# A change to a kernel

A Trainium2 kernel in Tile for eight cores. Each change is traced through the code before it is run; then its result is given, and at the end why.

## The inputs

From the reference program:

~~~python
kernel_name = 'mk_adaln_d1_jaxref_r8_edb1f9'
~~~

The reference program's inputs, by name, type and shape, before any split over the cores:

~~~text
L0_attn_x: bfloat16 [1, 2048, 256]
L0_attn_A_log: bfloat16 [256, 16]
L0_attn_D_param: bfloat16 [256]
L0_attn_x_proj_w: bfloat16 [160, 256]
L0_attn_dt_proj_w: bfloat16 [256, 128]
L0_attn_dt_proj_b: bfloat16 [256]
L0_ffn_gate_w: bfloat16 [704, 256]
L0_ffn_up_w: bfloat16 [704, 256]
L0_ffn_down_w: bfloat16 [256, 704]
L0_ffn_gate_s: bfloat16 [704]
L0_ffn_up_s: bfloat16 [704]
L0_ffn_down_s: bfloat16 [256]
L0_c: bfloat16 [1, 256]
L0_wmod: bfloat16 [256, 1536]
~~~

## The kernel

This version passes the check below.

~~~python
import numpy as np
import concourse.bass as bass
import concourse.tile as tile
from concourse import mybir
DT = mybir.dt
ALU = mybir.AluOpType
AF = mybir.ActivationFunctionType
AX = mybir.AxisListType
F32, BF = DT.float32, DT.bfloat16
NR = 88
EIGHT = ("core_a", "core_b", "hbm")
ALL = [list(range(8))]
def input_shard_spec():
    return {"L0_attn_x": (None, EIGHT, None), "L0_ffn_gate_w": (EIGHT, None), "L0_ffn_up_w": (EIGHT, None),
            "L0_ffn_down_w": (EIGHT, None), "L0_ffn_gate_s": (EIGHT,), "L0_ffn_up_s": (EIGHT,), "L0_ffn_down_s": (EIGHT,)}
def kernel(tc, ins, outs):
    nc = tc.nc
    V, S, P, T, Y = nc.vector, nc.scalar, nc.gpsimd, nc.tensor, nc.sync
    out = outs[0]
    x = ins["L0_attn_x"][0]
    mask_tab = nc.inline_tensor(np.tril(np.ones((8, 8), np.float32), -1), name="mask_tab")
    pid = nc.sync.partition_id()
    with tc.sbuf_pool(name="sb", bufs=1) as sb, tc.psum_pool(name="ps", bufs=1) as ps, \
            tc.tile_pool(name="dr", bufs=1, space=bass.MemoryType.DRAM) as dr:
        def t(shape, dt, name):
            return sb.tile(shape, dt, name=name)
        everyS = t([128, 8, 2], F32, "everyS")
        everyH = [t([128, 8, 16], F32, "everyH%d" % h) for h in range(2)]
        full = [t([128, 8, 256], BF, "full%d" % j) for j in range(2)]
        everyW = t([128, 8, 576], BF, "everyW")
        shared = [everyW[:], everyS[:], everyH[0][:], everyH[1][:], full[0][:], full[1][:]]
        eng = mybir.EngineType
        with tc.manual_schedule(engines={eng.PE, eng.DVE, eng.Activation, eng.Pool, eng.SP}):
            xt = t([128, 2, 256], BF, "xt")
            wmod = t([128, 2, 1536], BF, "wmod")
            ccol = t([128, 2], BF, "ccol")
            dtw = t([128, 2, 128], BF, "dtw")
            xpw = t([128, 256], BF, "xpw")
            bcw = t([32, 256], BF, "bcw")
            alog = t([128, 2, 16], BF, "alog")
            dtb = t([1, 256], BF, "dtb")
            dpar = t([128, 2], BF, "dpar")
            mask = t([128, 8], F32, "mask")
            sc = t([NR, 2], BF, "sc")
            dns = t([32, 1], BF, "dns")
            wn = t([NR, 2, 256], BF, "wn")
            dwn = t([32, 8, 96], BF, "dwn")
            wmg = t([128, 2, 128], BF, "wmg")
            sendW = t([128, 576], BF, "sendW")
            ident = t([128, 128], BF, "ident")
            zeros = t([128, 512], BF, "zeros")
            ones = t([1, 256], BF, "ones")
            mhalf = t([128, 2], F32, "mhalf")
            dumi = t([1, 1], F32, "dumi")
            dumo = t([1, 8], F32, "dumo")
            apr = [t([128, 16, 128], F32, "apr%d" % h) for h in range(2)]
            hs = [t([128, 16, 128], BF, "hs%d" % h) for h in range(2)]
            E = [t([128, 16, 130], BF, "E%d" % h) for h in range(2)]
            wa = [t([128, 16, 128], BF, "wa%d" % h) for h in range(2)]
            qq = [t([128, 16, 128], BF, "qq%d" % h) for h in range(2)]
            ae = [t([128, 16, 128], BF, "ae%d" % h) for h in range(2)]
            G = [t([128, 16, 128], BF, "G%d" % h) for h in range(2)]
            ch = [[t([128, 16, 128], BF, "ch%d%d" % (h, j)) for j in range(2)] for h in range(2)]
            ec = [[t([128, 16, 128], BF, "ec%d%d" % (h, j)) for j in range(2)] for h in range(2)]
            sendH = [t([128, 16], F32, "sendH%d" % h) for h in range(2)]
            hc = [t([128, 16], F32, "hc%d" % h) for h in range(2)]
            hw = [t([128, 16, 8], F32, "hw%d" % h) for h in range(2)]
            dH = [t([128, 16, 128], BF, "dH%d" % h) for h in range(2)]
            W = t([128, 2, 16, 8], F32, "W")
            py = [ps.tile([128, 256], F32, name="py%d" % j, tag="py%d" % j, bufs=1) for j in range(2)]
            def pa():
                return ps.tile([128, 512], F32, name="pa", tag="pa", bufs=3)
            def pb():
                return ps.tile([128, 512], F32, name="pb", tag="pb", bufs=2)
            def pm():
                return ps.tile([128, 512], F32, name="pm", tag="pm", bufs=1)
            def fl(ap):
                return ap.rearrange("p a b -> p (a b)")
            def diag(out_ap, col, n):
                P.affine_select(out=out_ap, in_=col.unsqueeze(2).to_broadcast([128, n, 128]), compare_op=ALU.is_equal,
                                fill=0.0, base=0, pattern=[[0, n], [-1, 128]], channel_multiplier=1)
            V.memset(wmg[:], 0.0)
            V.memset(dwn[:, :, 88:96], 0.0)
            wmv = ins["L0_wmod"].rearrange("(k p) n -> p k n", p=128)
            Y.dma_start(out=xt[:], in_=x.rearrange("(p two) d -> p two d", two=2))
            S.dma_start(out=dtw[:], in_=ins["L0_attn_dt_proj_w"].rearrange("(k p) r -> p k r", p=128))
            P.dma_start(out=alog[:], in_=ins["L0_attn_A_log"].rearrange("(k p) n -> p k n", p=128))
            Y.dma_start(out=ccol[:], in_=ins["L0_c"].rearrange("o (k p) -> p (o k)", p=128))
            Y.dma_start(out=xpw[:], in_=ins["L0_attn_x_proj_w"][0:128, :])
            Y.dma_start(out=wmod[:, :, 0:512], in_=wmv[:, :, 0:512])
            Y.dma_start(out=bcw[:], in_=ins["L0_attn_x_proj_w"][128:160, :])
            Y.dma_start(out=dtb[:], in_=ins["L0_attn_dt_proj_b"][:].unsqueeze(0))
            Y.dma_start(out=wmod[:, :, 512:1280], in_=wmv[:, :, 512:1280])
            Y.dma_start(out=dpar[:], in_=ins["L0_attn_D_param"].rearrange("(k p) -> p k", p=128))
            Y.dma_start(out=dns[:], in_=ins["L0_ffn_down_s"].rearrange("(p o) -> p o", o=1))
            for j, nm in enumerate(("gate", "up")):
                Y.dma_start(out=sc[:, j:j + 1], in_=ins["L0_ffn_%s_s" % nm].rearrange("(p o) -> p o", o=1))
            Y.dma_start(out=wmg[:, :, 0:32], in_=wmv[:, :, bass.ds(pid * 32 + 1280, 32)])
            Y.dma_start(out=mask[:], in_=mask_tab[bass.ds(pid, 1), :].to_broadcast([128, 8]))
            V.memset(ident[:], 0.0)
            V.memset(zeros[:], 0.0)
            V.memset(mhalf[:], -0.5)
            V.memset(dumi[:], 0.0)
            V.memset(ones[:], 1.0)
            S.activation(out=dumo[:, 0:1], in_=dumi[:], func=AF.Exp)
            P.affine_select(out=ident[:], in_=ident[:], compare_op=ALU.not_equal, fill=1.0, base=0,
                            pattern=[[-1, 128]], channel_multiplier=1)
            for h in range(2):
                P.memset(apr[h][:, :, 0:1], 0.0)
                P.memset(E[h][:, :, 0:1], 1.0)
                P.memset(ch[h][0][:, :, 0:1], 0.0)
            def warm(k):
                for _ in range(k):
                    p = pm()
                    T.matmul(p[:], zeros[:, 0:128], zeros[:], start=True, stop=True)
            for j in range(2):
                T.matmul(py[j][:], zeros[:, 0:128], zeros[:, 0:256], start=True, stop=False, skip_group_check=True)
            warm(3)
            st = t([128, 2, 6], F32, "st")
            mv = t([128, 2, 2], F32, "mv")
            ve = t([128, 2], F32, "ve")
            rs = t([128, 2], F32, "rs")
            xn = t([128, 2, 256], BF, "xn")
            sg = t([128, 2], F32, "sg")
            cs = t([128, 2], BF, "cs")
            mod = t([128, 6, 2], F32, "mod")
            Aexp = t([128, 2, 16], F32, "Aexp")
            An = t([128, 2, 16], BF, "An")
            dA = [t([128, 16, 128], BF, "dA%d" % h) for h in range(2)]
            def modul(lo, hi, c):
                p = pa()
                for m in range(lo, hi):
                    for h in range(2):
                        for k in range(2):
                            c0 = m * 256 + h * 128
                            T.matmul(p[:, m * 2 + h:m * 2 + h + 1], wmg[:, k, :] if m == 5 else wmod[:, k, c0:c0 + 128], cs[:, k:k + 1],
                                     start=(k == 0), stop=(k == 1))
                return p
            def modev(p, lo, hi, c):
                V.tensor_copy(out=mod[:, lo:hi, :].rearrange("p a b -> p (a b)"), in_=p[:, lo * 2:hi * 2])
                V.tensor_scalar(out=mod[:, c, :], in0=mod[:, c, :], scalar1=1.0, scalar2=None, op0=ALU.add)
            for j in range(2):
                V.bn_stats(out=st[:, j, :], in_=xt[:, j, :])
            for j in range(2):
                V.bn_aggr(out=mv[:, j, :], in_=st[:, j, :])
            V.tensor_scalar(out=ve[:], in0=mv[:, :, 1], scalar1=1e-5, scalar2=None, op0=ALU.add)
            P.tensor_tensor(out=rs[:], in0=ve[:], in1=mhalf[:], op=ALU.pow)
            S.activation(out=sg[:], in_=ccol[:], func=AF.Exp, scale=-1.0)
            V.tensor_scalar(out=sg[:], in0=sg[:], scalar1=1.0, scalar2=None, op0=ALU.add)
            V.reciprocal(out=sg[:], in_=sg[:])
            V.tensor_tensor(out=cs[:], in0=sg[:], in1=ccol[:], op=ALU.mult)
            for j in range(2):
                V.tensor_scalar(out=xn[:, j, :], in0=xt[:, j, :], scalar1=mv[:, j, 0:1], scalar2=rs[:, j:j + 1],
                                op0=ALU.subtract, op1=ALU.mult)
            dtwT = t([128, 256], BF, "dtwT")
            pw = ps.tile([128, 2, 128], BF, name="pw", tag="pb", bufs=2)
            for k in range(2):
                T.transpose(pw[:, k, :], dtw[:, k, :], ident[:])
            S.copy(out=dtwT[:], in_=fl(pw[:]))
            warm(1)
            S.activation(out=Aexp[:], in_=alog[:], func=AF.Exp)
            V.tensor_scalar(out=An[:], in0=Aexp[:], scalar1=-1.0, scalar2=None, op0=ALU.mult)
            diag(dA[0][:], An[:, 0, :], 16)
            w2 = t([128, 2, 256], BF, "w2")
            pq = pb()
            for k in range(2):
                T.matmul(pq[:, k * 256:(k + 1) * 256], xpw[:, k * 128:(k + 1) * 128], dtwT[:], start=True, stop=True)
            S.copy(out=fl(w2[:]), in_=pq[:])
            S.activation(out=dumo[:, 1:2], in_=Aexp[0:1, 0, 0:1], func=AF.Softplus)
            modev(modul(0, 2, 1), 0, 2, 1)
            wbc = t([128, 2, 32], BF, "wbc")
            pw2 = ps.tile([128, 2, 32], BF, name="pw2", tag="pb", bufs=2)
            for k in range(2):
                T.transpose(pw2[:, k, :], bcw[:, k * 128:(k + 1) * 128], ident[0:32, 0:32])
            dx = t([128, 2, 256], BF, "dx")
            dxt = t([128, 2, 256], BF, "dxt")
            dsum = t([128, 2, 128], BF, "dsum")
            Sb = t([128, 2, 128], BF, "Sb")
            sendS = t([128, 2], F32, "sendS")
            cbm = t([128, 16], F32, "cbm")
            cb = t([128, 1], F32, "cb")
            dcb = t([128, 128], BF, "dcb")
            dD = t([128, 2, 128], BF, "dD")
            gt = t([128, 2, 2], F32, "gt")
            gm = t([128, 2, 2], F32, "gm")
            dsf = t([32, 1], F32, "dsf")
            ddn = t([32, 32], BF, "ddn")
            z = t([128, 2, 128], BF, "z")
            dga = t([128, 2, 128], BF, "dga")
            mga = t([128, 2, 8], F32, "mga")
            dpg = t([128, 2], F32, "dpg")
            dsc = t([NR, 2, 96], BF, "dsc")
            Sm = t([128, 2, 8], F32, "Sm")
            Sp = t([128, 2, 8], F32, "Sp")
            px = ps.tile([128, 2, 256], BF, name="px", tag="pa", bufs=3)
            for j in range(2):
                for h in range(2):
                    T.transpose(px[:, h, j * 128:(j + 1) * 128], xn[:, j, h * 128:(h + 1) * 128], ident[:])
            pd = pb()
            for h in range(2):
                T.matmul(pd[:, h * 256:(h + 1) * 256], dtb[:, h * 128:(h + 1) * 128], ones[:], start=(h == 0), stop=False, skip_group_check=True)
            pmo = modul(2, 6, 4)
            hT = t([128, 2, 256], BF, "hT")
            V.tensor_scalar(out=hT[:, 0, :], in0=px[:, 0, :], scalar1=mod[:, 1, 0:1], scalar2=mod[:, 0, 0:1],
                            op0=ALU.mult, op1=ALU.add)
            V.tensor_scalar(out=hT[:, 1, :], in0=px[:, 1, :], scalar1=mod[:, 1, 1:2], scalar2=mod[:, 0, 1:2],
                            op0=ALU.mult, op1=ALU.add)
            V.tensor_copy(out=wbc[:], in_=pw2[:])
            pbt = pm()
            for j in range(2):
                for k in range(2):
                    T.matmul(pbt[:, j * 32:(j + 1) * 32], hT[:, k, j * 128:(j + 1) * 128], wbc[:, k, :],
                             start=(k == 0), stop=(k == 1))
            bct = t([128, 2, 32], BF, "bct")
            V.tensor_copy(out=fl(bct[:]), in_=pbt[:, 0:64])
            modev(pmo, 2, 6, 4)
            V.tensor_scalar(out=gt[:], in0=mod[:].rearrange("p (a three) h -> p a three h", three=3)[:, :, 2, :], scalar1=0.0, scalar2=2.0, op0=ALU.is_ge, op1=ALU.mult)
            V.scalar_tensor_tensor(out=gm[:], in0=mod[:].rearrange("p (a three) h -> p a three h", three=3)[:, :, 2, :], scalar=-1.0, in1=mod[:].rearrange("p (a three) h -> p a three h", three=3)[:, :, 2, :], op0=ALU.mult, op1=ALU.max)
            V.tensor_tensor(out=cbm[:], in0=bct[:, 0, 0:16], in1=bct[:, 0, 16:32], op=ALU.mult)
            V.tensor_scalar(out=gm[:], in0=gm[:], scalar1=0.25, scalar2=None, op0=ALU.max)
            V.tensor_reduce(out=cb[:], in_=cbm[:], op=ALU.add, axis=AX.X)
            V.scalar_tensor_tensor(out=gt[:], in0=gt[:], scalar=-1.0, in1=gm[:], op0=ALU.add, op1=ALU.mult)
            for k in range(2):
                for h in range(2):
                    T.matmul(pd[:, h * 256:(h + 1) * 256], w2[:, k, h * 128:(h + 1) * 128], hT[:, k, :], start=False, stop=(k == 1), skip_group_check=True)
            dl = t([128, 2, 256], BF, "dl")
            S.activation(out=fl(dl[:]), in_=pd[:], func=AF.Softplus)
            S.activation(out=dumo[:, 2:3], in_=dl[0:1, 0, 0:1], func=AF.Exp)
            pcc = pb()
            for k in range(2):
                T.matmul(pcc[0:16, 0:256], wbc[:, k, 16:32], hT[:, k, :], start=(k == 0), stop=(k == 1))
            cc16 = t([16, 256], BF, "cc16")
            M = [t([128, 16, 128], BF, "M%d" % j) for j in range(2)]
            for q, j in ((0, 1), (0, 0), (1, 1)):
                diag(M[j][:, q * 8:q * 8 + 8, :], bct[:, j, q * 8:q * 8 + 8], 8)
            with tc.collective(replica_groups=ALL, shared_outs=shared, sems=6) as cc:
                def bcast(i, dst, srcap, acq):
                    cc.remote_dma_broadcast_einops(dst, srcap, remote_sem=cc.sems[i], repeat="R p f -> S p R f")
                    cc.wait_inc(cc.sems[i], 16, acquire=[acq])
                def A1(g):
                    h, ns = g // 4, slice((g % 4) * 4, (g % 4) * 4 + 4)
                    pe = pa()
                    T.matmul(pe[:], dl[:, h, 128:256], fl(dA[h][:, ns, :]), start=True, stop=True)
                    S.activation(out=fl(wa[h][:, ns, :]), in_=pe[:], func=AF.Exp)
                def A2(g):
                    h, ns = g // 4, slice((g % 4) * 4, (g % 4) * 4 + 4)
                    pe = pa()
                    for n in range(4):
                        T.matmul(pe[:, n * 128:(n + 1) * 128], dA[h][:, (g % 4) * 4 + n, :], dsum[:, h, :], start=True, stop=True)
                    S.activation(out=apr[h][:, ns, 1:128], in_=pe[:].rearrange("p (n k) -> p n k", n=4)[:, :, 1:128], func=AF.Exp)
                def Q(g):
                    h, ns = g // 4, slice((g % 4) * 4, (g % 4) * 4 + 4)
                    V.tensor_tensor(out=qq[h][:, ns, :], in0=wa[h][:, ns, :],
                                    in1=dxt[:, 0:1, h * 128:(h + 1) * 128].to_broadcast([128, 4, 128]), op=ALU.mult)
                pps = {}
                def PP(g):
                    h, ns = g // 4, slice((g % 4) * 4, (g % 4) * 4 + 4)
                    pp = pps[g] = pb()
                    T.matmul(pp[:], dxt[:, 1, h * 128:(h + 1) * 128], fl(M[1][:, ns, :]), start=True, stop=False, skip_group_check=True)
                    for n in range(4):
                        m = (g % 4) * 4 + n
                        T.matmul(pp[:, n * 128:(n + 1) * 128], qq[h][:, m, :], M[0][:, m, :], start=False, stop=(n == 3), skip_group_check=True)
                def SC(g):
                    h, ns = g // 4, slice((g % 4) * 4, (g % 4) * 4 + 4)
                    V.tensor_tensor_scan(out=fl(hs[h][:, ns, :]), data0=fl(apr[h][:, ns, :]), data1=pps[g][:],
                                         initial=0.0, op0=ALU.mult, op1=ALU.add)
                def P2x(g, rhs, o):
                    pe = pa()
                    for n in range(4):
                        T.matmul(pe[:, n * 128:(n + 1) * 128], dA[g // 4][:, (g % 4) * 4 + n, :], rhs, start=True, stop=True)
                    S.activation(out=o, in_=pe[:].rearrange("p (n k) -> p n k", n=4), func=AF.Exp)
                def P2a(g):
                    h, ns = g // 4, slice((g % 4) * 4, (g % 4) * 4 + 4)
                    P2x(g, dl[:, h, 0:128], ae[h][:, ns, :])
                def P2b(g):
                    h, ns = g // 4, slice((g % 4) * 4, (g % 4) * 4 + 4)
                    P2x(g, Sb[:, h, :], E[h][:, ns, 1:129])
                def mul(e, o, a, b, n0, n1):
                    e.tensor_tensor(out=o[:, n0:n1, :], in0=a[:, n0:n1, :], in1=b[:, n0:n1, :], op=ALU.mult)
                CR = t([128, 16, 256], BF, "CR")
                Co, Ce = CR[:, :, 128:256], CR[:, :, 0:128]
                def mG(e, h, n0, n1):
                    mul(e, G[h], ae[h], Ce, n0, n1)
                def mEC(e, h, j, n0, n1):
                    if j:
                        mul(e, ec[h][1], E[h][:, :, 1:129], Co, n0, n1)
                    else:
                        mul(e, ec[h][0], E[h][:, :, 0:128], G[h], n0, n1)
                def mCH(e, h, j, n0, n1):
                    if j:
                        mul(e, ch[h][1], hs[h], Co, n0, n1)
                    else:
                        mul(e, ch[h][0][:, :, 1:128], hs[h][:, :, 0:127], G[h][:, :, 1:128], n0, n1)
                def carry(h):
                    V.tensor_tensor(out=hw[h][:], in0=W[:, h], in1=everyH[h][:].rearrange("p j n -> p n j"), op=ALU.mult)
                    V.tensor_reduce(out=hc[h][:], in_=hw[h][:], op=ALU.add, axis=AX.X)
                V.tensor_copy(out=cc16[:], in_=pcc[0:16, 0:256])
                cdr = dr.tile([16, 256], BF, name="cdr")
                Y.dma_start(out=cdr[:], in_=cc16[:])
                Y.dma_start(out=CR[:], in_=cdr[:].unsqueeze(0).to_broadcast([128, 16, 256]))
                for j, nm in enumerate(("gate", "up")):
                    Y.dma_start(out=wn[:, j, :], in_=ins["L0_ffn_%s_w" % nm][:, :])
                Y.dma_start(out=dwn[:, :, 0:88], in_=ins["L0_ffn_down_w"].rearrange("p (r c) -> p r c", r=8))
                V.tensor_tensor(out=dx[:], in0=dl[:], in1=hT[:], op=ALU.mult)
                V.tensor_tensor(out=dsum[:], in0=dl[:, :, 0:128], in1=dl[:, :, 128:256], op=ALU.add)
                def SB(h):
                    V.tensor_tensor_scan(out=Sb[:, h, :], data0=dsum[:, h, :], data1=zeros[:, 0:128], initial=0.0, op0=ALU.add, op1=ALU.add)
                SB(0)
                A1(0)
                pdx = ps.tile([128, 2, 256], BF, name="pdx", tag="pm", bufs=1)
                for j in range(2):
                    for h in range(2):
                        T.transpose(pdx[:, j, h * 128:(h + 1) * 128], dx[:, h, j * 128:(j + 1) * 128], ident[:])
                V.tensor_copy(out=dxt[:], in_=pdx[:])
                SB(1)
                V.tensor_copy(out=sendS[:], in_=Sb[:, :, 127])
                bcast(0, everyS[:], sendS[:], everyS[:])
                diag(M[0][:, 8:16, :], bct[:, 0, 8:16], 8)
                diag(dA[1][:], An[:, 1, :], 16)
                A2(0)
                A1(1)
                A2(1)
                A1(2)
                Q(0)
                V.tensor_tensor(out=dsf[:], in0=gt[0:32, 1, 0:1], in1=dns[:], op=ALU.mult)
                for j in range(2):
                    V.tensor_scalar(out=dsc[:, j, :], in0=ident[0:NR, 0:96], scalar1=sc[:, j:j + 1], scalar2=None, op0=ALU.mult)
                V.tensor_scalar(out=ddn[:], in0=ident[0:32, 0:32], scalar1=dsf[:], scalar2=None, op0=ALU.mult)
                V.tensor_tensor(out=dpg[:], in0=gt[:, 0, :], in1=dpar[:], op=ALU.mult)
                V.tensor_scalar(out=dcb[:], in0=ident[:], scalar1=cb[:], scalar2=None, op0=ALU.mult)
                diag(dga[:], gt[:, 0, :], 2)
                diag(dD[:], dpg[:], 2)
                Q(1)
                PP(0)
                A2(2)
                A1(3)
                SC(0)
                PP(1)
                A2(3)
                Q(2)
                SC(1)
                P2a(0)
                P2b(0)
                PP(2)
                A1(4)
                A2(4)
                Q(3)
                SC(2)
                P2a(1)
                PP(3)
                P2b(1)
                V.tensor_tensor(out=Sm[:], in0=everyS[:].rearrange("p j h -> p h j"), in1=mask[:].unsqueeze(1).to_broadcast([128, 2, 8]), op=ALU.mult)
                for h in range(2):
                    V.tensor_scalar(out=mga[:, h, :], in0=mask[:], scalar1=gt[:, 0, h:h + 1], scalar2=None, op0=ALU.mult)
                    V.tensor_tensor_scan(out=Sp[:, h, :], data0=Sm[:, h, :], data1=zeros[:, 0:8], initial=0.0, op0=ALU.add, op1=ALU.add)
                Q(4)
                for h in range(2):
                    V.tensor_scalar(out=Sp[:, h, :], in0=Sp[:, h, :], scalar1=-1.0, scalar2=Sp[:, h, 7:8], op0=ALU.mult, op1=ALU.add)
                for h in range(2):
                    P.tensor_tensor(out=W[:, h], in0=An[:, h, :].unsqueeze(2).to_broadcast([128, 16, 8]),
                                    in1=Sp[:, h, :].unsqueeze(1).to_broadcast([128, 16, 8]), op=ALU.mult)
                mG(P, 0, 0, 4)
                SC(3)
                V.tensor_copy(out=sendH[0][:], in_=hs[0][:, :, 127])
                bcast(1, everyH[0][:], sendH[0][:], everyH[0][:])
                mG(P, 0, 4, 8)
                A1(5)
                A2(5)
                PP(4)
                P2a(2)
                P2b(2)
                S.activation(out=W[:], in_=W[:], func=AF.Exp)
                for h in range(2):
                    P.tensor_tensor(out=W[:, h], in0=W[:, h], in1=mga[:, h:h + 1, :].to_broadcast([128, 16, 8]), op=ALU.mult)
                mG(P, 0, 8, 12)
                Q(5)
                SC(4)
                A1(6)
                PP(5)
                A2(6)
                P2a(3)
                P2b(3)
                mG(P, 0, 12, 16)
                mEC(P, 0, 1, 0, 8)
                Q(6)
                SC(5)
                PP(6)
                A1(7)
                A2(7)
                P2a(4)
                P2b(4)
                pw3 = pm()
                for j in range(2):
                    for k in range(2):
                        c0 = (j * 2 + k) * 96
                        T.matmul(pw3[:, c0:c0 + 96], wn[:, j, k * 128:(k + 1) * 128], dsc[:, j, :], start=True, stop=True)
                svw = sendW[:].rearrange("p (c q) -> p c q", c=16)
                S.copy(out=svw[:, :, 0:24].rearrange("p c (jk a) -> p jk c a", a=6), in_=pw3[:, 0:384].rearrange("p (jk c a) -> p jk c a", jk=4, c=16))
                pw4 = pm()
                for a in range(6):
                    T.matmul(pw4[:, a * 32:a * 32 + 32], fl(dwn[:])[:, a::6], ddn[:], start=True, stop=True)
                S.copy(out=svw[:, :, 24:36].rearrange("p c (a e) -> p a c e", a=6), in_=pw4[:, 0:192].rearrange("p (a c e) -> p a c e", a=6, c=16))
                Q(7)
                SC(6)
                PP(7)
                carry(0)
                SC(7)
                V.tensor_copy(out=sendH[1][:], in_=hs[1][:, :, 127])
                bcast(2, everyH[1][:], sendH[1][:], everyH[1][:])
                bcast(5, everyW[:], sendW[:], everyW[:])
                diag(dH[0][:], hc[0][:], 16)
                mEC(P, 0, 1, 8, 16)
                pz = pm()
                for h in range(2):
                    T.matmul(pz[:, h * 128:(h + 1) * 128], dxt[:, 0, h * 128:(h + 1) * 128], dcb[:], start=True, stop=True)
                P2a(5)
                P2b(5)
                P2a(6)
                P2b(6)
                S.copy(out=fl(z[:]), in_=pz[:, 0:256])
                P2a(7)
                P2b(7)
                for j in range(2):
                    for h in range(2):
                        T.matmul(py[j][:, h * 128:(h + 1) * 128], hT[:, h, j * 128:(j + 1) * 128], dD[:, h, :], start=False, stop=False, skip_group_check=True)
                for h in range(2):
                    T.matmul(py[0][:, h * 128:(h + 1) * 128], z[:, h, :], dga[:, h, :], start=False, stop=False, skip_group_check=True)
                for j in range(2):
                    T.matmul(py[j][:], ident[:], xt[:, j, :], start=False, stop=False, skip_group_check=True)
                def ysum(h, j, a, rhs, last=False):
                    for n in range(16):
                        T.matmul(py[j][:, h * 128:(h + 1) * 128], a[:, n, :], rhs[:, h, :] if rhs is dga else rhs[:, n, :], start=False,
                                 stop=(last and n == 15), skip_group_check=True)
                mCH(V, 1, 1, 0, 16)
                mCH(V, 0, 1, 0, 16)
                ysum(1, 1, ch[1][1], dga)
                mEC(V, 1, 1, 0, 16)
                ysum(0, 1, ch[0][1], dga)
                carry(1)
                diag(dH[1][:, 8:16, :], hc[1][:, 8:16], 8)
                for n in range(8):
                    if n < 4:
                        V.tensor_scalar(out=dH[1][:, n, :], in0=ident[:], scalar1=hc[1][:, n:n + 1], scalar2=None, op0=ALU.mult)
                    else:
                        S.activation(out=dH[1][:, n, :], in_=ident[:], func=AF.Copy, scale=hc[1][:, n:n + 1])
                mCH(V, 0, 0, 0, 16)
                ysum(0, 1, ec[0][1], dH[0])
                mG(P, 1, 0, 4)
                mG(P, 1, 4, 8)
                ysum(1, 1, ec[1][1], dH[1], True)
                S.activation(out=dumo[:, 3:4], in_=dH[1][0:1, 7, 0:1], func=AF.Silu)
                mEC(V, 0, 0, 0, 16)
                ysum(0, 0, ch[0][0], dga)
                x1 = t([128, 2, 256], F32, "x1")
                st2 = t([128, 2, 6], F32, "st2")
                mv2 = t([128, 2, 2], F32, "mv2")
                rs2 = t([128, 2], F32, "rs2")
                xn2 = [[t([128, 128], BF, "xn2%d%d" % (j, h)) for h in range(2)] for j in range(2)]
                h2 = [[t([128, 128], BF, "h2%d%d" % (j, h)) for h in range(2)] for j in range(2)]
                sil = t([128, 2, 6, 128], BF, "sil")
                hd = t([128, 2, 6, 128], BF, "hd")
                res = t([128, 2, 256], BF, "res")
                ov = out[0].rearrange("(r p two) d -> p r two d", r=8, two=2)
                def x1stat(j):
                    V.bn_stats(out=st2[:, j, :], in_=py[j][:])
                    V.bn_aggr(out=mv2[:, j, :], in_=st2[:, j, :])
                    V.tensor_scalar(out=rs2[:, j:j + 1], in0=mv2[:, j, 1:2], scalar1=1e-5, scalar2=None, op0=ALU.add)
                    P.tensor_tensor(out=rs2[:, j:j + 1], in0=rs2[:, j:j + 1], in1=mhalf[:, 0:1], op=ALU.pow)
                def xnorm(j):
                    for h in range(2):
                        V.tensor_scalar(out=xn2[j][h][:], in0=py[j][:, h * 128:(h + 1) * 128], scalar1=mv2[:, j, 0:1], scalar2=rs2[:, j:j + 1],
                                        op0=ALU.subtract, op1=ALU.mult)
                    pt = [ps.tile([128, 128], BF, name="pt%d" % h, tag=tg, bufs=b) for h, (tg, b) in enumerate((("pb", 2), ("pm", 1)))]
                    for h in range(2):
                        T.transpose(pt[h][:], xn2[j][h][:], ident[:])
                    S.activation(out=h2[j][0][:], in_=pt[0][:], func=AF.Identity, scale=mod[:, 4, 0:1], bias=mod[:, 3, 0:1])
                    V.tensor_scalar(out=h2[j][1][:], in0=pt[1][:], scalar1=mod[:, 4, 1:2], scalar2=mod[:, 3, 1:2],
                                    op0=ALU.mult, op1=ALU.add)
                def x1copy(j):
                    S.copy(out=x1[:, j, :], in_=py[j][:])
                pgs = {}
                def GU(j, a):
                    pg = pgs[j, a] = pa()
                    for g_, nm in enumerate(("gate", "up")):
                        for it in range(a, a + 2):
                            c0 = (g_ * 2 + it - a) * 128
                            for k in range(2):
                                T.matmul(pg[:, c0:c0 + 128], fl(everyW[:])[:, (g_ * 2 + k) * 6 + it::36], h2[j][k][:], start=(k == 0), stop=(k == 1))
                    S.activation(out=fl(sil[:, j, a:a + 2, :]), in_=pg[:, 0:256], func=AF.Silu)
                def HD(j, a):
                    V.tensor_tensor(out=fl(hd[:, j, a:a + 2, :]), in0=fl(sil[:, j, a:a + 2, :]), in1=pgs[j, a][:, 256:512], op=ALU.mult)
                pos = {}
                def DN(j, a, b):
                    if a == 0:
                        pos[j] = pb()
                    for it in range(a, b):
                        T.matmul(pos[j][:, 0:256].rearrange("p (rc e) -> p rc e", e=2), hd[:, j, it, :],
                                 everyW[:].rearrange("p r (c q) -> p (r c) q", q=36)[:, :, 24 + it * 2:26 + it * 2], start=(it == 0), stop=(it == 5))
                def FIN(j):
                    V.tensor_tensor(out=res[:, j, :], in0=pos[j][:, 0:256], in1=x1[:, j, :], op=ALU.add)
                    bcast(4 - j, full[j][:], res[:, j, :], full[j][:])
                    Y.dma_start(out=ov[:, :, j, :], in_=full[j][:])
                x1stat(1)
                mG(V, 1, 12, 16)
                mG(P, 1, 8, 12)
                ysum(0, 0, ec[0][0], dH[0])
                xnorm(1)
                mCH(V, 1, 0, 0, 16)
                GU(1, 0)
                x1copy(1)
                GU(1, 2)
                GU(1, 4)
                ysum(1, 0, ch[1][0], dga)
                HD(1, 0)
                HD(1, 2)
                mEC(V, 1, 0, 0, 16)
                ysum(1, 0, ec[1][0], dH[1], True)
                HD(1, 4)
                DN(1, 0, 6)
                x1stat(0)
                FIN(1)
                xnorm(0)
                x1copy(0)
                GU(0, 0)
                GU(0, 2)
                GU(0, 4)
                HD(0, 0)
                HD(0, 2)
                DN(0, 0, 4)
                HD(0, 4)
                DN(0, 4, 6)
                FIN(0)
~~~

## The check

Each version is built for the chip and then run in the instruction-level simulator with its race detector on. The run must end, and the outputs must be finite and agree with the reference within bounds. A version can fail by a data race, a semaphore race, a deadlock, NaN or inf, wrong values, a read of memory that it has not written, or a refusal by the build. The simulator fills memory that was never written with NaN and refuses most reads of bytes that still belong to an earlier tile. Tile gives a tile its slot at its first write; tiles of one tag take their slots in the order in which the code first writes them, while other ready work may be reordered; a deadlock over slots is found when the kernel is built.

## Change 1, to the kernel above

~~~diff
--- before.py
+++ after.py
@@ -109,10 +109,10 @@
                 P.memset(apr[h][:, :, 0:1], 0.0)
                 P.memset(E[h][:, :, 0:1], 1.0)
                 P.memset(ch[h][0][:, :, 0:1], 0.0)
-            def warm(k):
+            def warm(k, n=512):
                 for _ in range(k):
                     p = pm()
-                    T.matmul(p[:], zeros[:, 0:128], zeros[:], start=True, stop=True)
+                    T.matmul(p[:, 0:n], zeros[:, 0:128], zeros[:, 0:n], start=True, stop=True)
             for j in range(2):
                 T.matmul(py[j][:], zeros[:, 0:128], zeros[:, 0:256], start=True, stop=False, skip_group_check=True)
             warm(3)
@@ -124,11 +124,9 @@
             sg = t([128, 2], F32, "sg")
             cs = t([128, 2], BF, "cs")
             mod = t([128, 6, 2], F32, "mod")
-            Aexp = t([128, 2, 16], F32, "Aexp")
-            An = t([128, 2, 16], BF, "An")
+            Ap = t([128, 2, 16], BF, "Ap")
             dA = [t([128, 16, 128], BF, "dA%d" % h) for h in range(2)]
-            def modul(lo, hi, c):
-                p = pa()
+            def modul(lo, hi, p):
                 for m in range(lo, hi):
                     for h in range(2):
                         for k in range(2):
@@ -158,16 +156,18 @@
                 T.transpose(pw[:, k, :], dtw[:, k, :], ident[:])
             S.copy(out=dtwT[:], in_=fl(pw[:]))
             warm(1)
-            S.activation(out=Aexp[:], in_=alog[:], func=AF.Exp)
-            V.tensor_scalar(out=An[:], in0=Aexp[:], scalar1=-1.0, scalar2=None, op0=ALU.mult)
-            diag(dA[0][:], An[:, 0, :], 16)
+            warm(1, 192)
+            S.activation(out=Ap[:], in_=alog[:], func=AF.Exp)
+            diag(dA[0][:], Ap[:, 0, :], 16)
+            diag(dA[1][:, 0:4, :], Ap[:, 1, 0:4], 4)
             w2 = t([128, 2, 256], BF, "w2")
             pq = pb()
             for k in range(2):
                 T.matmul(pq[:, k * 256:(k + 1) * 256], xpw[:, k * 128:(k + 1) * 128], dtwT[:], start=True, stop=True)
             S.copy(out=fl(w2[:]), in_=pq[:])
-            S.activation(out=dumo[:, 1:2], in_=Aexp[0:1, 0, 0:1], func=AF.Softplus)
-            modev(modul(0, 2, 1), 0, 2, 1)
+            S.activation(out=dumo[:, 1:2], in_=Ap[0:1, 0, 0:1], func=AF.Softplus)
+            warm(1, 96)
+            modev(modul(0, 2, pa()), 0, 2, 1)
             wbc = t([128, 2, 32], BF, "wbc")
             pw2 = ps.tile([128, 2, 32], BF, name="pw2", tag="pb", bufs=2)
             for k in range(2):
@@ -199,39 +199,34 @@
             pd = pb()
             for h in range(2):
                 T.matmul(pd[:, h * 256:(h + 1) * 256], dtb[:, h * 128:(h + 1) * 128], ones[:], start=(h == 0), stop=False, skip_group_check=True)
-            pmo = modul(2, 6, 4)
+            warm(3)
             hT = t([128, 2, 256], BF, "hT")
             V.tensor_scalar(out=hT[:, 0, :], in0=px[:, 0, :], scalar1=mod[:, 1, 0:1], scalar2=mod[:, 0, 0:1],
                             op0=ALU.mult, op1=ALU.add)
             V.tensor_scalar(out=hT[:, 1, :], in0=px[:, 1, :], scalar1=mod[:, 1, 1:2], scalar2=mod[:, 0, 1:2],
                             op0=ALU.mult, op1=ALU.add)
             V.tensor_copy(out=wbc[:], in_=pw2[:])
+            for j in range(2):
+                V.tensor_scalar(out=dsc[:, j, :], in0=ident[0:NR, 0:96], scalar1=sc[:, j:j + 1], scalar2=None, op0=ALU.mult)
+            for k in range(2):
+                for h in range(2):
+                    T.matmul(pd[:, h * 256:(h + 1) * 256], w2[:, k, h * 128:(h + 1) * 128], hT[:, k, :], start=False, stop=(k == 1), skip_group_check=True)
             pbt = pm()
             for j in range(2):
                 for k in range(2):
                     T.matmul(pbt[:, j * 32:(j + 1) * 32], hT[:, k, j * 128:(j + 1) * 128], wbc[:, k, :],
                              start=(k == 0), stop=(k == 1))
             bct = t([128, 2, 32], BF, "bct")
+            pcc = pb()
+            for k in range(2):
+                T.matmul(pcc[0:16, 0:256], wbc[:, k, 16:32], hT[:, k, :], start=(k == 0), stop=(k == 1))
             V.tensor_copy(out=fl(bct[:]), in_=pbt[:, 0:64])
-            modev(pmo, 2, 6, 4)
-            V.tensor_scalar(out=gt[:], in0=mod[:].rearrange("p (a three) h -> p a three h", three=3)[:, :, 2, :], scalar1=0.0, scalar2=2.0, op0=ALU.is_ge, op1=ALU.mult)
-            V.scalar_tensor_tensor(out=gm[:], in0=mod[:].rearrange("p (a three) h -> p a three h", three=3)[:, :, 2, :], scalar=-1.0, in1=mod[:].rearrange("p (a three) h -> p a three h", three=3)[:, :, 2, :], op0=ALU.mult, op1=ALU.max)
-            V.tensor_tensor(out=cbm[:], in0=bct[:, 0, 0:16], in1=bct[:, 0, 16:32], op=ALU.mult)
-            V.tensor_scalar(out=gm[:], in0=gm[:], scalar1=0.25, scalar2=None, op0=ALU.max)
-            V.tensor_reduce(out=cb[:], in_=cbm[:], op=ALU.add, axis=AX.X)
-            V.scalar_tensor_tensor(out=gt[:], in0=gt[:], scalar=-1.0, in1=gm[:], op0=ALU.add, op1=ALU.mult)
-            for k in range(2):
-                for h in range(2):
-                    T.matmul(pd[:, h * 256:(h + 1) * 256], w2[:, k, h * 128:(h + 1) * 128], hT[:, k, :], start=False, stop=(k == 1), skip_group_check=True)
             dl = t([128, 2, 256], BF, "dl")
             S.activation(out=fl(dl[:]), in_=pd[:], func=AF.Softplus)
             S.activation(out=dumo[:, 2:3], in_=dl[0:1, 0, 0:1], func=AF.Exp)
-            pcc = pb()
-            for k in range(2):
-                T.matmul(pcc[0:16, 0:256], wbc[:, k, 16:32], hT[:, k, :], start=(k == 0), stop=(k == 1))
             cc16 = t([16, 256], BF, "cc16")
             M = [t([128, 16, 128], BF, "M%d" % j) for j in range(2)]
-            for q, j in ((0, 1), (0, 0), (1, 1)):
+            for q, j in ((0, 1), (0, 0)):
                 diag(M[j][:, q * 8:q * 8 + 8, :], bct[:, j, q * 8:q * 8 + 8], 8)
             with tc.collective(replica_groups=ALL, shared_outs=shared, sems=6) as cc:
                 def bcast(i, dst, srcap, acq):
@@ -241,13 +236,13 @@
                     h, ns = g // 4, slice((g % 4) * 4, (g % 4) * 4 + 4)
                     pe = pa()
                     T.matmul(pe[:], dl[:, h, 128:256], fl(dA[h][:, ns, :]), start=True, stop=True)
-                    S.activation(out=fl(wa[h][:, ns, :]), in_=pe[:], func=AF.Exp)
+                    S.activation(out=fl(wa[h][:, ns, :]), in_=pe[:], func=AF.Exp, scale=-1.0)
                 def A2(g):
                     h, ns = g // 4, slice((g % 4) * 4, (g % 4) * 4 + 4)
                     pe = pa()
                     for n in range(4):
                         T.matmul(pe[:, n * 128:(n + 1) * 128], dA[h][:, (g % 4) * 4 + n, :], dsum[:, h, :], start=True, stop=True)
-                    S.activation(out=apr[h][:, ns, 1:128], in_=pe[:].rearrange("p (n k) -> p n k", n=4)[:, :, 1:128], func=AF.Exp)
+                    S.activation(out=apr[h][:, ns, 1:128], in_=pe[:].rearrange("p (n k) -> p n k", n=4)[:, :, 1:128], func=AF.Exp, scale=-1.0)
                 def Q(g):
                     h, ns = g // 4, slice((g % 4) * 4, (g % 4) * 4 + 4)
                     V.tensor_tensor(out=qq[h][:, ns, :], in0=wa[h][:, ns, :],
@@ -268,7 +263,7 @@
                     pe = pa()
                     for n in range(4):
                         T.matmul(pe[:, n * 128:(n + 1) * 128], dA[g // 4][:, (g % 4) * 4 + n, :], rhs, start=True, stop=True)
-                    S.activation(out=o, in_=pe[:].rearrange("p (n k) -> p n k", n=4), func=AF.Exp)
+                    S.activation(out=o, in_=pe[:].rearrange("p (n k) -> p n k", n=4), func=AF.Exp, scale=-1.0)
                 def P2a(g):
                     h, ns = g // 4, slice((g % 4) * 4, (g % 4) * 4 + 4)
                     P2x(g, dl[:, h, 0:128], ae[h][:, ns, :])
@@ -305,59 +300,70 @@
                 V.tensor_tensor(out=dsum[:], in0=dl[:, :, 0:128], in1=dl[:, :, 128:256], op=ALU.add)
                 def SB(h):
                     V.tensor_tensor_scan(out=Sb[:, h, :], data0=dsum[:, h, :], data1=zeros[:, 0:128], initial=0.0, op0=ALU.add, op1=ALU.add)
+                V.tensor_tensor(out=cbm[:], in0=bct[:, 0, 0:16], in1=bct[:, 0, 16:32], op=ALU.mult)
                 SB(0)
+                V.tensor_reduce(out=cb[:], in_=cbm[:], op=ALU.add, axis=AX.X)
                 A1(0)
                 pdx = ps.tile([128, 2, 256], BF, name="pdx", tag="pm", bufs=1)
                 for j in range(2):
                     for h in range(2):
                         T.transpose(pdx[:, j, h * 128:(h + 1) * 128], dx[:, h, j * 128:(j + 1) * 128], ident[:])
+                SB(1)
                 V.tensor_copy(out=dxt[:], in_=pdx[:])
-                SB(1)
                 V.tensor_copy(out=sendS[:], in_=Sb[:, :, 127])
                 bcast(0, everyS[:], sendS[:], everyS[:])
+                diag(M[1][:, 8:16, :], bct[:, 1, 8:16], 8)
                 diag(M[0][:, 8:16, :], bct[:, 0, 8:16], 8)
-                diag(dA[1][:], An[:, 1, :], 16)
+                diag(dA[1][:, 4:8, :], Ap[:, 1, 4:8], 4)
+                diag(dA[1][:, 8:16, :], Ap[:, 1, 8:16], 8)
                 A2(0)
+                pmo = pm()
+                modul(2, 6, pmo)
                 A1(1)
+                V.tensor_copy(out=mod[:, 2:6, :].rearrange("p a b -> p (a b)"), in_=pmo[:, 4:12])
+                V.tensor_scalar(out=dcb[:], in0=ident[:], scalar1=cb[:], scalar2=None, op0=ALU.mult)
+                V.tensor_scalar(out=gt[:], in0=mod[:].rearrange("p (a three) h -> p a three h", three=3)[:, :, 2, :], scalar1=0.0, scalar2=2.0, op0=ALU.is_ge, op1=ALU.mult)
+                V.scalar_tensor_tensor(out=gm[:], in0=mod[:].rearrange("p (a three) h -> p a three h", three=3)[:, :, 2, :], scalar=-1.0, in1=mod[:].rearrange("p (a three) h -> p a three h", three=3)[:, :, 2, :], op0=ALU.mult, op1=ALU.max)
+                Q(0)
+                PP(0)
                 A2(1)
                 A1(2)
-                Q(0)
+                V.tensor_scalar(out=gm[:], in0=gm[:], scalar1=0.25, scalar2=None, op0=ALU.max)
+                V.tensor_scalar(out=mod[:, 4, :], in0=mod[:, 4, :], scalar1=1.0, scalar2=None, op0=ALU.add)
+                V.scalar_tensor_tensor(out=gt[:], in0=gt[:], scalar=-1.0, in1=gm[:], op0=ALU.add, op1=ALU.mult)
+                Q(1)
+                SC(0)
+                PP(1)
                 V.tensor_tensor(out=dsf[:], in0=gt[0:32, 1, 0:1], in1=dns[:], op=ALU.mult)
-                for j in range(2):
-                    V.tensor_scalar(out=dsc[:, j, :], in0=ident[0:NR, 0:96], scalar1=sc[:, j:j + 1], scalar2=None, op0=ALU.mult)
+                V.tensor_tensor(out=dpg[:], in0=gt[:, 0, :], in1=dpar[:], op=ALU.mult)
+                for h in range(2):
+                    V.tensor_scalar(out=mga[:, h, :], in0=mask[:], scalar1=gt[:, 0, h:h + 1], scalar2=None, op0=ALU.mult)
                 V.tensor_scalar(out=ddn[:], in0=ident[0:32, 0:32], scalar1=dsf[:], scalar2=None, op0=ALU.mult)
-                V.tensor_tensor(out=dpg[:], in0=gt[:, 0, :], in1=dpar[:], op=ALU.mult)
-                V.tensor_scalar(out=dcb[:], in0=ident[:], scalar1=cb[:], scalar2=None, op0=ALU.mult)
                 diag(dga[:], gt[:, 0, :], 2)
                 diag(dD[:], dpg[:], 2)
-                Q(1)
-                PP(0)
                 A2(2)
                 A1(3)
-                SC(0)
-                PP(1)
                 A2(3)
                 Q(2)
                 SC(1)
+                V.tensor_tensor(out=Sm[:], in0=everyS[:].rearrange("p j h -> p h j"), in1=mask[:].unsqueeze(1).to_broadcast([128, 2, 8]), op=ALU.mult)
                 P2a(0)
                 P2b(0)
                 PP(2)
                 A1(4)
                 A2(4)
                 Q(3)
+                for h in range(2):
+                    V.tensor_tensor_scan(out=Sp[:, h, :], data0=Sm[:, h, :], data1=zeros[:, 0:8], initial=0.0, op0=ALU.add, op1=ALU.add)
                 SC(2)
+                for h in range(2):
+                    V.tensor_scalar(out=Sp[:, h, :], in0=Sp[:, h, :], scalar1=-1.0, scalar2=Sp[:, h, 7:8], op0=ALU.mult, op1=ALU.add)
                 P2a(1)
                 PP(3)
                 P2b(1)
-                V.tensor_tensor(out=Sm[:], in0=everyS[:].rearrange("p j h -> p h j"), in1=mask[:].unsqueeze(1).to_broadcast([128, 2, 8]), op=ALU.mult)
-                for h in range(2):
-                    V.tensor_scalar(out=mga[:, h, :], in0=mask[:], scalar1=gt[:, 0, h:h + 1], scalar2=None, op0=ALU.mult)
-                    V.tensor_tensor_scan(out=Sp[:, h, :], data0=Sm[:, h, :], data1=zeros[:, 0:8], initial=0.0, op0=ALU.add, op1=ALU.add)
                 Q(4)
                 for h in range(2):
-                    V.tensor_scalar(out=Sp[:, h, :], in0=Sp[:, h, :], scalar1=-1.0, scalar2=Sp[:, h, 7:8], op0=ALU.mult, op1=ALU.add)
-                for h in range(2):
-                    P.tensor_tensor(out=W[:, h], in0=An[:, h, :].unsqueeze(2).to_broadcast([128, 16, 8]),
+                    P.tensor_tensor(out=W[:, h], in0=Ap[:, h, :].unsqueeze(2).to_broadcast([128, 16, 8]),
                                     in1=Sp[:, h, :].unsqueeze(1).to_broadcast([128, 16, 8]), op=ALU.mult)
                 mG(P, 0, 0, 4)
                 SC(3)
@@ -369,7 +375,7 @@
                 PP(4)
                 P2a(2)
                 P2b(2)
-                S.activation(out=W[:], in_=W[:], func=AF.Exp)
+                S.activation(out=W[:], in_=W[:], func=AF.Exp, scale=-1.0)
                 for h in range(2):
                     P.tensor_tensor(out=W[:, h], in0=W[:, h], in1=mga[:, h:h + 1, :].to_broadcast([128, 16, 8]), op=ALU.mult)
                 mG(P, 0, 8, 12)
@@ -389,17 +395,6 @@
                 A2(7)
                 P2a(4)
                 P2b(4)
-                pw3 = pm()
-                for j in range(2):
-                    for k in range(2):
-                        c0 = (j * 2 + k) * 96
-                        T.matmul(pw3[:, c0:c0 + 96], wn[:, j, k * 128:(k + 1) * 128], dsc[:, j, :], start=True, stop=True)
-                svw = sendW[:].rearrange("p (c q) -> p c q", c=16)
-                S.copy(out=svw[:, :, 0:24].rearrange("p c (jk a) -> p jk c a", a=6), in_=pw3[:, 0:384].rearrange("p (jk c a) -> p jk c a", jk=4, c=16))
-                pw4 = pm()
-                for a in range(6):
-                    T.matmul(pw4[:, a * 32:a * 32 + 32], fl(dwn[:])[:, a::6], ddn[:], start=True, stop=True)
-                S.copy(out=svw[:, :, 24:36].rearrange("p c (a e) -> p a c e", a=6), in_=pw4[:, 0:192].rearrange("p (a c e) -> p a c e", a=6, c=16))
                 Q(7)
                 SC(6)
                 PP(7)
@@ -407,14 +402,25 @@
                 SC(7)
                 V.tensor_copy(out=sendH[1][:], in_=hs[1][:, :, 127])
                 bcast(2, everyH[1][:], sendH[1][:], everyH[1][:])
+                diag(dH[0][:], hc[0][:], 16)
                 bcast(5, everyW[:], sendW[:], everyW[:])
-                diag(dH[0][:], hc[0][:], 16)
                 mEC(P, 0, 1, 8, 16)
                 pz = pm()
                 for h in range(2):
                     T.matmul(pz[:, h * 128:(h + 1) * 128], dxt[:, 0, h * 128:(h + 1) * 128], dcb[:], start=True, stop=True)
                 P2a(5)
                 P2b(5)
+                pw3 = pb()
+                for j in range(2):
+                    for k in range(2):
+                        c0 = (j * 2 + k) * 96
+                        T.matmul(pw3[:, c0:c0 + 96], wn[:, j, k * 128:(k + 1) * 128], dsc[:, j, :], start=True, stop=True)
+                svw = sendW[:].rearrange("p (c q) -> p c q", c=16)
+                S.copy(out=svw[:, :, 0:24].rearrange("p c (jk a) -> p jk c a", a=6), in_=pw3[:, 0:384].rearrange("p (jk c a) -> p jk c a", jk=4, c=16))
+                pw4 = pb()
+                for a in range(6):
+                    T.matmul(pw4[:, a * 32:a * 32 + 32], fl(dwn[:])[:, a::6], ddn[:], start=True, stop=True)
+                S.copy(out=svw[:, :, 24:36].rearrange("p c (a e) -> p a c e", a=6), in_=pw4[:, 0:192].rearrange("p (a c e) -> p a c e", a=6, c=16))
                 P2a(6)
                 P2b(6)
                 S.copy(out=fl(z[:]), in_=pz[:, 0:256])
~~~

### Trace

1. The hunks in order:
- `warm(k, n=512)`: writes the first n columns of a `pm` tile.
- `Aexp`/`An` are replaced by a bf16 `Ap`; `modul` now takes its PSUM tile.
- Two short warms are added. `dA[0]` is built from `Ap`, and `dA[1][:, 0:4]` is built early.
- `modul(2, 6)` at `pd` is replaced by `warm(3)`. The `dsc`, `pd` matmul and `pcc` work moves up, and the gate chain leaves.
- `M[1]` 8:16 leaves the first loop.
- `scale=-1.0` is added to A1, A2 and P2x.
- Inside the collective: `cbm`/`cb` move, SB(1) swaps with the `dxt` copy, and the remaining diags are placed. `pmo = pm()`, the gates, `mga`, Sm and Sp are re-placed, with `Ap` in W.
- `scale=-1.0` is added to the W exponential.
- The `pw3`/`pw4` block is removed before Q(7).
- `diag(dH[0])` goes ahead of `bcast(5, ...)`. The `pw3`/`pw4` block returns after P2b(5), on tag `pb`.

2. Warm shapes: n is 512, 192 or 96, so each output is 2048, 768 or 384 bytes in one 2 KiB bank. Both `zeros` operands are in range (512 columns). Each is a start=True matmul in its own `pm` tile, and nobody reads it. The open `py` groups occupy other tiles, hence other banks, so their bits survive. This closes.

3. Does the sign survive? Before, `An = -exp(alog)` fed the diagonals. Now `Ap = exp(alog)` is positive, and the exponent gets its minus sign in four places: A1, A2, P2x (both P2a and P2b) and `S.activation(out=W[:], ..., scale=-1.0)`. W's product reads `Ap[:, h, :]`. An ACTIVATE computes func(scale*in+bias), so every decay equals exp(-A*delta). No reader of `An` or `Aexp` remains; the dummy Softplus reads `Ap[0:1, 0, 0:1]`, already written. The rounding to bf16 happens once, as before.

4. Are all of `dA[1]` and M written before use? `dA[1]` 0:4 is written early, then 4:8 and 8:16 before A2(0). Its first readers are A1(4) (0:4), A1(5) (4:8) and A1(6), A1(7) (8:16). The union is 0:16. For M, the loop gives `M[1]` 0:8 and `M[0]` 0:8, and both 8:16 halves follow bcast(0). PP(0), PP(1) read 0:8; PP(2), the first to read 8:12, comes later. Complete.

5. Slots of `pb` (two) early on: pw takes slot 0, pq slot 1, pw2 slot 0, pd slot 1, pcc slot 0. pcc needs pw2's reader, `V.tensor_copy(out=wbc[:], in_=pw2[:])`, which stands earlier. `pd` accumulates in its own bank: one start at h=0, then the bias for h=1 finds clear bits and overwrites, and four accumulating matmuls follow. Then PP(0) takes slot 1 after the Softplus of pd, and PP(1) takes slot 0 after the `cc16` copy of pcc. PP(2) follows SC(0) and PP(3) follows SC(1) in the code. No cycle.

6. Slots of `pm` (one): warm tiles, pbt (read into `bct`), pdx (read into `dxt`), pmo, then pz. `pmo` is first written after the `dxt` copy is traced. `modul(2, 6, pmo)` writes columns 4 through 11, and the copy reads `pmo[:, 4:12]`, 8 columns into `mod[:, 2:6, :]`, also 8 values. The per-column start/stop pairs finish before the next column starts, so clearing the bank's bits harms no open sum.

7. The gate chain: gt and gm read mod chunks 2 and 5. The +1 to chunk 4 touches neither, and comes before `xnorm` uses chunk 4. gt is final before dsf, dpg, mga, dga and dD. `cb` is reduced before dcb. `dsc` reads `sc`, loaded by DMA earlier, and `ident`. Sm reads everyS after bcast(0), whose `wait_inc` acquires it; Sp runs scan, then the subtraction, before W. Closed.

8. Who writes `sendW` before broadcast 5? The code is now, in order:
`bcast(2, everyH[1][:], ...)`
`diag(dH[0][:], hc[0][:], 16)`
`bcast(5, everyW[:], sendW[:], everyW[:])`
then mEC, pz, P2a(5), P2b(5), and only then
`S.copy(out=svw[:, :, 0:24]..., in_=pw3...)` and `S.copy(out=svw[:, :, 24:36]..., in_=pw4...)`.
Searching for any other writer of `sendW`: it is declared with `t([128, 576], BF, "sendW")`, no memset covers it, and `svw` is its only alias, defined below the broadcast. Before the change both copies stood ahead of Q(7), so the broadcast read 576 finished columns (16 groups of 36: 24 from pw3, 12 from pw4).

9. Could dependency tracking place the copies first? Dependencies follow program order: a later write to bytes an earlier instruction reads becomes a write-after-read edge, so the copies wait for the broadcast. The reordering that is allowed cannot turn this into a read-after-write. `sendW` has also had no first write at that point, so it owns no slot when it is read. All 128 x 576 elements (1152 bytes per partition) are unwritten on every core and every schedule.

10. The remaining places: pw3 on `pb` follows PP(6), PP(7); its predecessors are drained by SC(6) and SC(7). pw4 takes the other slot. pz holds `pm` until the `z` copy, and no `pm` request stands between. No deadlock here. The row split of pw3 (384 columns) and pw4 (192 columns) fits a bank.

11. Weighing: steps 2 to 7 and 10 close. Step 8 is certain: the weight broadcast reads `sendW` ahead of its only writers. If the read were let through, `everyW` would hold NaN where GU and DN read it. The unwritten read itself comes first, so the forecast is a read of memory never written, ahead of NaN in an output.

Verdict before the run: it reads memory that it has not written, or goes out of bounds (chance of passing: 2 in 100).

### Result

The version read memory that it had not written, or went out of bounds.

~~~text
concourse.bass_interp.WorkerFailure: Worker process crashed during simulation: 1 (exit code 1), 2 (exit code 1), 3 (exit code 1), 4 (exit code 1), 6 (exit code 1), 7 (exit code 1)
Worker 1 raised RuntimeError: Attempt to read data for sbuf tensor sendW_127 (id: 27) accessed memory that's uninitialized
(The other workers' errors are in this exception's `raised`, and on stderr.)
~~~

## Trying a fix

Step 8 found this fault: `sendW_127` in worker 1's message is the 576-column `sendW`, read by `bcast(5, ...)` ahead of both `svw` copies. The send has to follow the `24:36` copy, which keeps the moved matmuls and their `pb` slots.

~~~diff
--- before.py
+++ after.py
@@ -404,5 +404,4 @@
                 bcast(2, everyH[1][:], sendH[1][:], everyH[1][:])
                 diag(dH[0][:], hc[0][:], 16)
-                bcast(5, everyW[:], sendW[:], everyW[:])
                 mEC(P, 0, 1, 8, 16)
                 pz = pm()
@@ -422,4 +421,5 @@
                     T.matmul(pw4[:, a * 32:a * 32 + 32], fl(dwn[:])[:, a::6], ddn[:], start=True, stop=True)
                 S.copy(out=svw[:, :, 24:36].rearrange("p c (a e) -> p a c e", a=6), in_=pw4[:, 0:192].rearrange("p (a c e) -> p a c e", a=6, c=16))
+                bcast(5, everyW[:], sendW[:], everyW[:])
                 P2a(6)
                 P2b(6)
~~~

Both copies now precede the send, and 16 groups of 24 + 12 columns fill all 576. `everyW` is first read in GU, later still. The broadcasts keep their order 0, 1, 2, 5, 3, 4, and no tile changes its slot. What remains is a fault that the early read hid, such as a race or a slot wait in the moved gate and `pmo` lines; their order, recounted, shows none. Chance of passing: 90 in 100.

The patched version passed the check.

The pass confirms the cause: with the send below both copies, the read has its producers, so the patch cures the fault (the patched version was not run on a chip). The sign change, the gate moves and the late `pw3`/`pw4` block stay. Given up is the send's place next to `diag(dH[0])`; putting that block above the send instead would give the read the same producers (not run), but would undo the block's move past `P2b(5)`.

## Why change 1 failed

A send must stand after the lines that write the bytes it is to carry. Tile takes dependencies from program order, so a write that stands below a read waits for it and cannot feed it. Before the change both copies stood ahead of `Q(7)`, above the broadcast.

A chip would be harmed as well, by the code's order (not run): it would push whatever bytes SBUF held to all eight cores, and `GU` and `DN` would use them as weights from `everyW`.

The trace in hindsight. The forecast was right, and by the real cause. Step 8 decided it by listing the writers against the broadcast, and step 9 rightly closed reordering as an escape. The verdict did not need step 9's remark about the slot: the message reports uninitialized memory. The pass of the patched version, which keeps the sign change, the gate moves and the `pb` tiles `pw3` and `pw4`, agrees with the closures in steps 2 to 7 and 10, in the simulator only.

To carry over. When a block that fills a buffer is moved later, or a reader of that buffer earlier, check that every write whose bytes the reader needs, through aliases such as `svw` too, still stands above it, be it a broadcast or any other read; Tile's program-order tracking will hold late writes behind the read.
